# A change to a kernel

A Trainium2 kernel in Tile for eight cores. Each change is traced through the code before it is run; then its result is given, and at the end why.

## The inputs

From the reference program:

~~~python
kernel_name = 'mk_prb_d1_jaxref_r8_53a8ca'
_drawn_inputs = setup_float32
def setup_float32(seed: int=0):
    np.random.seed(seed)
    _w = jnp.asarray
    def _L0_attn_setup():
        import math
        import jax, jax.numpy as jnp
        import numpy as np
        B, T, C, H = (1, 512, 128, 16)
        HD = C // H
        def get_slopes(n):
            def pow2(n):
                start = 2 ** (-2 ** (-(math.log2(n) - 3)))
                return [start * start ** i for i in range(n)]
            if math.log2(n).is_integer():
                return pow2(n)
            cp2 = 2 ** math.floor(math.log2(n))
            return pow2(cp2) + get_slopes(2 * cp2)[0::2][:n - cp2]
        key = jax.random.key(0)
        ks = jax.random.split(key, 5)
        x = jax.random.normal(ks[0], (B, T, C), dtype=jnp.float32)
        mk = lambda k: 0.02 * jax.random.normal(k, (C, C), dtype=jnp.float32)
        return {'x': x, 'Wq': mk(ks[1]), 'bq': jnp.zeros((C,), jnp.float32), 'Wk': mk(ks[2]), 'bk': jnp.zeros((C,), jnp.float32), 'Wv': mk(ks[3]), 'bv': jnp.zeros((C,), jnp.float32), 'Wo': 0.02 / math.sqrt(24) * jax.random.normal(ks[4], (C, C), dtype=jnp.float32), 'bo': jnp.zeros((C,), jnp.float32)}
    _L0_attn_in = _L0_attn_setup()
    def _L0_ffn_setup():
        import jax, jax.numpy as jnp
        import numpy as np
        D_MODEL = 128
        HIDDEN = 512
        NUM_EXPERTS = 8
        TOP_K = 2
        DEPTH = 12
        DEPTH_SCALE = 1.0 / np.sqrt(DEPTH)
        key = jax.random.key(0)
        k_x, k_r, k_g, k_u, k_d = jax.random.split(key, 5)
        s_in = 1.0 / np.sqrt(D_MODEL)
        s_hid = 1.0 / np.sqrt(HIDDEN)
        return {'x': jax.random.normal(k_x, (2, 256, D_MODEL), dtype=jnp.float32), 'Wr': jax.random.normal(k_r, (D_MODEL, NUM_EXPERTS), dtype=jnp.float32) * s_in, 'Wg': jax.random.normal(k_g, (NUM_EXPERTS, D_MODEL, HIDDEN), dtype=jnp.float32) * s_in, 'Wu': jax.random.normal(k_u, (NUM_EXPERTS, D_MODEL, HIDDEN), dtype=jnp.float32) * s_in, 'Wd': jax.random.normal(k_d, (NUM_EXPERTS, HIDDEN, D_MODEL), dtype=jnp.float32) * s_hid}
    _L0_ffn_in = _L0_ffn_setup()
    _d = {'L0_attn_x': _L0_attn_in['x'], 'L0_attn_Wq': _L0_attn_in['Wq'], 'L0_attn_bq': _L0_attn_in['bq'], 'L0_attn_Wk': _L0_attn_in['Wk'], 'L0_attn_bk': _L0_attn_in['bk'], 'L0_attn_Wv': _L0_attn_in['Wv'], 'L0_attn_bv': _L0_attn_in['bv'], 'L0_attn_Wo': _L0_attn_in['Wo'], 'L0_attn_bo': _L0_attn_in['bo'], 'L0_ffn_Wr': _L0_ffn_in['Wr'], 'L0_ffn_Wg': _L0_ffn_in['Wg'], 'L0_ffn_Wu': _L0_ffn_in['Wu'], 'L0_ffn_Wd': _L0_ffn_in['Wd']}
    _x0 = _d['L0_attn_x']
    _d['L0_attn_x'] = jax.random.normal(jax.random.fold_in(jax.random.key(0), 1), (4, 1024, 128), dtype=_x0.dtype)
    del _x0
    return _d
def setup_float32(seed=0):
    import zlib
    import numpy as np
    out = dict(_drawn_inputs(seed))
    spreads = {'L0_attn_bq': (0.0, 0.8),
     'L0_attn_bk': (0.0, 0.8),
     'L0_attn_bv': (0.0, 0.8),
     'L0_attn_bo': (0.0, 0.1)}
    factors = {'L0_attn_Wq': 8.0, 'L0_attn_Wk': 8.0, 'L0_attn_Wv': 8.0, 'L0_attn_Wo': 8.0}
    for name, (base, spread) in spreads.items():
        noise = np.random.default_rng([zlib.crc32(name.encode()), seed]).standard_normal(out[name].shape)
        drawn = base * np.exp(spread * noise) if base else spread * noise
        out[name] = jnp.asarray(drawn.astype(out[name].dtype))
    for name, factor in factors.items():
        out[name] = (out[name] * factor).astype(out[name].dtype)
    return out
def setup_inputs():
    return {k: jnp.asarray(v).astype(jnp.bfloat16) for k, v in setup_float32(0).items()}
~~~

## The kernel

This version passes the check below.

~~~python
import contextlib
import math
import ml_dtypes
import numpy as np
import concourse.bass as bass
from concourse import mybir
BF = mybir.dt.bfloat16
F32 = mybir.dt.float32
U32 = mybir.dt.uint32
AF = mybir.ActivationFunctionType
ALU = mybir.AluOpType
AX = mybir.AxisListType
NH = 16
HD = 8
SC = 1.0 / math.sqrt(8.0)
CAP = 192
HC = CAP // 2
NBF = ml_dtypes.bfloat16
RMIN = 1e-30
RMAX = 1e25
BIG = 1e36
def input_shard_spec():
    return {"L0_attn_x": (("core_a", "core_b"), None, None)}
def _f32cols(a):
    a = np.ascontiguousarray(a.astype(np.float32))
    return a.view(np.uint16).view(NBF)
def _consts():
    slopes = np.array([2.0 ** (-0.5 * (i + 1)) for i in range(NH)], np.float64) * math.sqrt(8.0)
    s_hi = slopes.astype(NBF)
    s_mid = (slopes - s_hi.astype(np.float64)).astype(NBF)
    cc = np.zeros((4, 1024 + 512), NBF)
    k = np.arange(1024)
    q = 2 * np.arange(512)
    for o, v in ((0, k), (1024, q)):
        cc[0, o : o + len(v)] = 1.0
        cc[1, o : o + len(v)] = (v // 8) * 8 - 1024
        cc[2, o : o + len(v)] = v % 8 + 1
        cc[3, o : o + len(v)] = 1.0
    lw = np.zeros((3, 2, 2, 8, 16), NBF)
    for h in range(8):
        for g in range(2):
            a, b = s_hi[8 * g + h], s_mid[8 * g + h]
            lw[0, 1, g, h, 8:10] = 1.0
            lw[1, 1, g, h, 10:12] = 1.0
            lw[2, 1, g, h, 12:15] = 1.0
            lw[2, 0, g, h, 8:12] = np.array([a, b, a, b])
            lw[0:2, 0, g, h, 12] = -a
    lc = np.concatenate([lw.reshape(3, 512), cc[1:4]], axis=1)
    hx = np.zeros((128, 8, 128), NBF)
    for h in range(8):
        hx[16 * h : 16 * h + 16, h] = 1.0
    st = np.zeros((128, CAP + 256), NBF)
    st[:, 0:CAP] = np.arange(CAP)[None, :]
    o = CAP
    st[:, o : o + 128] = (np.arange(128)[:, None] < np.arange(128)[None, :]).astype(np.float32)
    st[:, o + 128 : o + 256] = 1.0
    s2 = np.zeros((128, 8 + 8 + 32), np.float32)
    s2[:, 0:8] = np.arange(8)[None, :]
    s2[:, 8:16] = np.arange(8)[None, :] * CAP
    s2[:, 16:24] = (256 * np.arange(4)[:, None] + np.arange(2)[None, :]).reshape(1, 8) + 2 * np.arange(128)[:, None]
    dyn = np.zeros((2, 128, 64 + 4), NBF)
    for hb in range(2):
        p = np.arange(128)[:, None]
        c = np.arange(64)[None, :]
        dyn[hb, :, 0:64] = np.where(p <= 2 * c + hb, 0.0, -1e30)
        dyn[hb, :, 64:68] = _f32cols(np.tile(np.array([[1.0 - hb, float(hb)]]), (128, 1)))
    fm = np.zeros((2, 128, 1792 + 960), NBF)
    p = np.arange(128)[:, None]
    for hb in range(2):
        fm[hb, :, 0:1792] = np.where(np.arange(1792)[None, :] - 768 <= 2 * p + hb, 0.0, -1e38)
        fm[hb, :, 1792:] = np.where(p <= 2 * (np.arange(960)[None, :] - 448) + hb, 0.0, -1e38)
    return lc, hx, np.eye(128).astype(NBF), st, s2, dyn, fm
def kernel(tc, ins, outs):
    nc = tc.nc
    x = ins["L0_attn_x"]
    out = outs[0]
    lc_np, hx_np, id_np, st_np, s2_np, dyn_np, fm_np = _consts()
    lc_d = nc.inline_tensor(lc_np, name="lc_const")
    hx_d = nc.inline_tensor(hx_np, name="hx_const")
    id_d = nc.inline_tensor(id_np, name="id_const")
    st_d = nc.inline_tensor(st_np, name="st_const")
    s2_d = nc.inline_tensor(s2_np, name="s2_const")
    dyn_d = nc.inline_tensor(dyn_np, name="dyn_const")
    fm_d = nc.inline_tensor(fm_np, name="fm_const")
    zdr = tc.dram_tile([1024, 128], BF, name="zdr")
    tdr = tc.dram_tile([8 * CAP, 1], U32, name="tdr")
    with (
        tc.sbuf_pool(name="cst", bufs=1) as cst,
        tc.sbuf_pool(name="wk", bufs=4) as wk,
        tc.psum_pool(name="ps", bufs=1) as ps,
    ):
        nc.scalar.preload_act_table_set("natural_log_exp_and_others")
        x_sb = cst.tile([128, 2, 4, 128], BF, name="x_sb")
        xv = x[0].rearrange("(a p i) c -> p a i c", a=2, i=4)
        nc.sync.dma_start(out=x_sb[:, 0], in_=xv[:, 0])
        warm = cst.tile([128, 512], BF, name="warm")
        wk_p = cst.tile([128, 2, 8, 16], BF, name="wk_p")
        wq_p = cst.tile([128, 2, 2, 8, 16], BF, name="wq_p")
        lc = cst.tile([4, 512 + 1536], BF, name="lc")
        lw = lc[:, 0:512].rearrange("o (n g h d) -> o n g h d", n=2, g=2, h=8)
        cc = lc[:, 512:2048]
        epsb = cst.tile([128, 1], F32, name="epsb")
        va = [cst.tile([128, 4, 16, 10], BF, name=f"va{a}") for a in range(2)]
        ph = [cst.tile([128, 16, 128], BF, name=f"ph{k}") for k in range(2)]
        nc.vector.memset(lc[0:1, 0:512], 0.0)
        nc.vector.memset(warm[:], 0.0)
        nc.vector.memset(lc[0:1, 512:2048].bitcast(U32), 0x3F803F80)
        nc.vector.memset(epsb[:], -0.5)
        eps5 = cst.tile([128, 1], F32, name="eps5")
        nc.vector.memset(eps5[:], 1e-5)
        nc.vector.memset(wk_p[:], 0.0)
        nc.vector.memset(wq_p[:], 0.0)
        wps = ps.tile([128, 512], F32, name="wps", tag="gu", bufs=4)
        def keep_warm(k):
            for _ in range(k):
                nc.tensor.matmul(wps[:], warm[:, 0:128], warm[:], start=True, stop=True)
        wqkv = cst.tile([128, 3, 128], BF, name="wqkv")
        ident_t = cst.tile([128, 128], BF, name="ident_t")
        ident = ident_t[:]
        hx = cst.tile([128, 8, 128], BF, name="hx")
        for n, k in enumerate(("bq", "bk")):
            nc.scalar.dma_start(out=lw[0:1, n, :, :, 0:8], in_=ins["L0_attn_" + k][:].rearrange("(o g h d) -> o g h d", o=1, g=2, h=8), allow_slow_non_contiguous=True)
        nc.sync.dma_start(out=lc[1:4], in_=lc_d[:, :])
        nc.gpsimd.dma_start(out=wqkv[:, 1, :], in_=ins["L0_attn_Wk"][:, :])
        pid = nc.gpsimd.partition_id()
        dyn = cst.tile([128, 68], BF, name="dyn")
        nc.gpsimd.dma_start(out=dyn[:], in_=dyn_d[bass.ds(pid % 2, 1), :, :].rearrange("o p f -> p (o f)"))
        nc.sync.dma_start(out=ident, in_=id_d[:, :])
        nc.scalar.dma_start(out=x_sb[:, 1], in_=xv[:, 1])
        nc.sync.dma_start(out=wqkv[:, 0, :], in_=ins["L0_attn_Wq"][:, :])
        nc.sync.dma_start(out=hx[:], in_=hx_d[:, :, :])
        nc.sync.dma_start(out=wqkv[:, 2, :], in_=ins["L0_attn_Wv"][:, :])
        for a in range(2):
            nc.gpsimd.memset(va[a][:, :, :, 8:9], 1.0)
        for k in range(2):
            nc.gpsimd.memset(ph[k][:, :, 0:64], 0.0)
        cmask = dyn[:, 0:64]
        sel = dyn[:, 64:68].bitcast(F32)
        st = cst.tile([128, st_np.shape[1]], BF, name="st")
        nc.sync.dma_start(out=st[:], in_=st_d[:, :])
        iota = st[:, 0:CAP]
        tri = st[:, CAP : 128 + CAP]
        ones = st[:, 128 + CAP : 256 + CAP]
        one_row = st[0:1, 128 + CAP : 129 + CAP]
        wr = cst.tile([128, 8], BF, name="wr")
        nc.sync.dma_start(out=wr[:], in_=ins["L0_ffn_Wr"][:, :])
        s2 = cst.tile([128, s2_np.shape[1]], F32, name="s2")
        nc.sync.dma_start(out=s2[:], in_=s2_d[:, :])
        iota8 = s2[:, 0:8]
        ecap = s2[:, 8:16]
        row = cst.tile([128, 4, 2], U32, name="row")
        sidx0 = cst.tile([HC, 16], U32, name="sidx0")
        nc.gpsimd.memset(sidx0[:], 1024)
        wg = cst.tile([128, 8, 512], BF, name="wg")
        wu = cst.tile([128, 8, 512], BF, name="wu")
        wd = cst.tile([128, 8, 4, 128], BF, name="wd")
        bvr = cst.tile([1, 128], BF, name="bvr")
        nc.sync.dma_start(out=bvr[:], in_=ins["L0_attn_bv"][:].rearrange("(o c) -> o c", o=1))
        xq_res = cst.tile([128, 4, 128], BF, name="xq_res")
        x2 = x[0].rearrange("(t p two) c -> two p t c", two=2, p=128)
        wo = cst.tile([128, 128], BF, name="wo")
        bo = cst.tile([128, 128], BF, name="bo")
        gv = ins["L0_ffn_Wg"][:, :, :].rearrange("e p f -> p e f")
        uv = ins["L0_ffn_Wu"][:, :, :].rearrange("e p f -> p e f")
        dv = ins["L0_ffn_Wd"][:, :, :].rearrange("e (k p) c -> p e k c", p=128)
        for e in range(0, 8, 2):
            nc.sync.dma_start(out=wg[:, e : e + 2, :], in_=gv[:, e : e + 2, :])
            nc.sync.dma_start(out=wu[:, e : e + 2, :], in_=uv[:, e : e + 2, :])
            if e == 0:
                nc.sync.dma_start(out=wo[:], in_=ins["L0_attn_Wo"][:, :])
            for ee in (e, e + 1):
                nc.sync.dma_start(out=wd[:, ee], in_=dv[:, ee])
            if e == 0:
                nc.sync.dma_start(out=bo[:], in_=ins["L0_attn_bo"][:].rearrange("(o c) -> o c", o=1).broadcast_to([128, 128]))
        wr2 = cst.tile([128, 2, 8], BF, name="wr2")
        id2 = cst.tile([128, 2, 128], BF, name="id2")
        nc.sync.dma_start(out=zdr[:, :].rearrange("(p k) c -> p (k c)", p=128), in_=warm[:].rearrange("p (o c) -> p o c", o=1).broadcast_to([128, 2, 512]))
        nc.sync.dma_start(out=tdr[:, :].rearrange("(p q) o -> p (q o)", p=HC), in_=sidx0[:])
        stats = cst.tile([128, 8, 6], F32, name="stats")
        mv = [cst.tile([128, 4, 2], F32, name=f"mv{a}") for a in range(2)]
        rstd = [cst.tile([128, 4], F32, name=f"rstd{a}") for a in range(2)]
        lnv = [cst.tile([128, 4], F32, name=f"lnv{a}") for a in range(2)]
        xn = cst.tile([128, 8, 128], BF, name="xn")
        xT = [cst.tile([128, 512], BF, name=f"xT{a}") for a in range(2)]
        kT = [cst.tile([128, 2, 512], BF, name=f"kT{a}") for a in range(2)]
        qs = [cst.tile([128, 2, 256], BF, name=f"qs{a}") for a in range(2)]
        qpad = [[cst.tile([128, 8, 128], BF, name=f"qpad{g}_{t}") for t in range(4)] for g in range(2)]
        kps, qps, xps, vps = {}, {}, {}, {}
        def consts(a, parts="kq"):
            tg = dict(tag="s", bufs=3) if a == 0 else dict(tag="gu", bufs=4)
            if "k" in parts:
                kps[a] = [ps.tile([128, 512], F32, name="kp", **tg) for _ in range(2)]
            if "q" in parts:
                qps[a] = ps.tile([128, 2, 256], F32, name="qp", tag="gu", bufs=4)
            for g in range(2 if "k" in parts else 0):
                nc.tensor.matmul(kps[a][g][:], lw[:, 1, g].rearrange("o h d -> o (h d)"), cc[:, 512 * a : 512 * a + 512], start=True, stop=False, skip_group_check=True)
            for g in range(2 if "q" in parts else 0):
                nc.tensor.matmul(qps[a][:, g, :], lw[:, 0, g].rearrange("o h d -> o (h d)"), cc[:, 1024 + 256 * a : 1280 + 256 * a], start=(g == 0), stop=False, skip_group_check=True)
        def bn(a, lo, hi):
            for i in range(lo, hi):
                nc.vector.bn_stats(stats[:, 4 * a + i, :], x_sb[:, a, i, :])
        def aggr(a):
            for i in range(4):
                nc.vector.bn_aggr(mv[a][:, i, :], stats[:, 4 * a + i, :])
        def rs0():
            nc.scalar.activation(lnv[0][:], mv[0][:, :, 1], AF.Ln, bias=eps5[:])
            nc.scalar.activation(rstd[0][:], lnv[0][:], AF.Exp, scale=-0.5)
        def rs(a):
            nc.gpsimd.tensor_scalar_add(lnv[a][:], mv[a][:, :, 1], 1e-5)
            nc.gpsimd.tensor_tensor(rstd[a][:], lnv[a][:], epsb[:].broadcast_to([128, 4]), ALU.pow)
        def scale_x(a, eng):
            for i in range(4):
                eng.tensor_scalar(xn[:, 4 * a + i, :], x_sb[:, a, i, :], mv[a][:, i, 0:1], rstd[a][:, i : i + 1], ALU.subtract, ALU.mult)
        def flip(a):
            xps[a] = ps.tile([128, 4, 128], BF, name="xT_ps", tag="o" if a == 0 else "gu", bufs=1 if a == 0 else 4)
            for i in range(4):
                nc.tensor.transpose(xps[a][:, i, :], xn[:, 4 * a + i, :], ident)
        def flip2(a, cp):
            cp(xT[a][:].rearrange("c (p i) -> c i p", i=4), xps[a][:])
        def proj_k(a):
            for g in range(2):
                nc.tensor.matmul(kps[a][g][:], wk_p[:, g].rearrange("p h d -> p (h d)"), xT[a][:], start=False, stop=True, skip_group_check=True)
        def proj_q(a):
            ev = xT[a][:].rearrange("p (j two) -> p two j", two=2)
            for g in range(2):
                for par in range(2):
                    nc.tensor.matmul(qps[a][:, g, :], wq_p[:, par, g].rearrange("p h d -> p (h d)"), ev[:, par, :], start=False, stop=(par == 1), skip_group_check=True)
        def proj_v(a):
            vps[a] = ps.tile([128, 4, 128], F32, name="vp", tag="gu", bufs=4)
            for i in range(4):
                nc.tensor.matmul(vps[a][:, i, :], xT[a][:, 128 * i : 128 * i + 128], wqkv[:, 2, :], start=True, stop=True)
        def evac_k(a, g, cp):
            cp(kT[a][:, g, :], kps[a][g][:])
        def evac_q(a):
            nc.vector.tensor_copy(qs[a][:], qps[a][:])
        def evac_v(a):
            nc.scalar.copy(va[a][:, :, :, 0:8], vps[a][:].rearrange("p i (h d) -> p i h d", d=8))
        def pad(eng, g, t):
            q = qs[t // 2][:, g, 128 * (t % 2) : 128 * (t % 2) + 128]
            eng.tensor_tensor(qpad[g][t][:], q.rearrange("p (o q) -> p o q", o=1).broadcast_to([128, 8, 128]), hx[:], ALU.mult)
        bvc = cst.tile([128, 1], F32, name="bvc")
        resid = cst.tile([128, 4, 128], F32, name="resid")
        lg = cst.tile([128, 4, 8], F32, name="lg")
        mx = cst.tile([128, 4, 8], F32, name="mx")
        ix = cst.tile([128, 4, 8], U32, name="ix")
        ixf = cst.tile([128, 4, 2], F32, name="ixf")
        oh = cst.tile([128, 4, 2, 8], F32, name="oh")
        sm = cst.tile([128, 4, 8], BF, name="sm")
        posm = cst.tile([128, 4, 8], F32, name="posm")
        ww = cst.tile([128, 4, 2], F32, name="ww")
        mo = [None] * 4
        xn_own = cst.tile([128, 4, 128], BF, name="xn_own")
        pm = cst.tile([128, 8, 4, CAP], BF, name="pm")
        xg = cst.tile([128, 8, CAP], BF, name="xg")
        yg = cst.tile([128, 4, 2, 128], BF, name="yg")
        base = cst.tile([128, 4, 8], F32, name="base")
        slot = cst.tile([128, 4, 2], F32, name="slot")
        slidx = cst.tile([128, 4, 2], U32, name="slidx")
        sidx = cst.tile([HC, 8, 2], U32, name="sidx")
        def route1():
            lg_ps = ps.tile([128, 4, 8], F32, name="lg_ps", tag="gu", bufs=4)
            xo_ps = ps.tile([128, 4, 128], F32, name="xo_ps", tag="gu", bufs=4)
            for t in range(4):
                ev = xT[t // 2][:, 256 * (t % 2) : 256 * (t % 2) + 256].rearrange("p (j two) -> p two j", two=2)
                for par in range(2):
                    nc.tensor.matmul(lg_ps[:, t, :], ev[:, par, :], wr2[:, par, :], start=(par == 0), stop=(par == 1))
            for t in range(4):
                ev = xT[t // 2][:, 256 * (t % 2) : 256 * (t % 2) + 256].rearrange("p (j two) -> p two j", two=2)
                for par in range(2):
                    nc.tensor.matmul(xo_ps[:, t, :], ev[:, par, :], id2[:, par, :], start=(par == 0), stop=(par == 1))
            nc.vector.tensor_copy(lg[:], lg_ps[:])
            for t in range(4):
                nc.vector.max(mx[:, t, :], lg[:, t, :])
            for t in range(4):
                nc.vector.max_index(ix[:, t, :], mx[:, t, :], lg[:, t, :])
            nc.vector.tensor_copy(ixf[:], ix[:, :, 0:2])
            i8b = iota8.rearrange("p (a b e) -> p a b e", a=1, b=1).broadcast_to([128, 4, 2, 8])
            ixb = ixf[:].rearrange("p t (k o) -> p t k o", o=1).broadcast_to([128, 4, 2, 8])
            nc.vector.tensor_tensor(oh[:], i8b, ixb, ALU.is_equal)
            nc.vector.tensor_tensor(sm[:], oh[:, :, 0, :], oh[:, :, 1, :], ALU.add)
            nc.vector.tensor_copy(xn_own[:], xo_ps[:])
        def route2():
            cum = ps.tile([128, 4, 8], F32, name="cum", tag="gu", bufs=4)
            for t in range(4):
                nc.tensor.matmul(cum[:, t, :], tri, sm[:, t, :], start=True, stop=(t == 0))
                for t2 in range(t):
                    nc.tensor.matmul(cum[:, t, :], ones, sm[:, t2, :], start=False, stop=(t2 == t - 1))
            nc.vector.scalar_tensor_tensor(posm[:], sm[:], -1024.0, cum[:], ALU.mult, ALU.add)
            nc.vector.tensor_scalar_add(posm[:], posm[:], 1024.0)
            ecb = ecap.rearrange("p (a e) -> p a e", a=1).broadcast_to([128, 4, 8])
            nc.vector.tensor_tensor(base[:], cum[:], ecb, ALU.add)
        dl = cst.tile([128, 4], F32, name="dl")
        ex = cst.tile([128, 4], F32, name="ex")
        dn = cst.tile([128, 4], F32, name="dn")
        def route4():
            nc.vector.tensor_tensor(dl[:], mx[:, :, 1], mx[:, :, 0], ALU.subtract)
        def route5():
            nc.scalar.activation(ex[:], dl[:], AF.Exp)
        def route3():
            bb = base[:].rearrange("p t (k e) -> p t k e", k=1).broadcast_to([128, 4, 2, 8])
            nc.vector.tensor_tensor(oh[:], oh[:], bb, ALU.mult)
            nc.vector.tensor_reduce(slot[:], oh[:], AX.X, ALU.add)
            nc.vector.tensor_scalar_min(slot[:], slot[:], float(8 * CAP - 1))
            nc.vector.tensor_copy(slidx[:], slot[:])
            nc.vector.tensor_copy(row[:].rearrange("p t k -> p (t k)"), s2[:, 16:24])
        def invert():
            ws = []
            for t in range(4):
                for k in range(2):
                    i = nc.gpsimd.indirect_dma_start(out=tdr[:, :], out_offset=bass.IndirectOffsetOnAxis(ap=slidx[:, t, k : k + 1], axis=0), in_=row[:, t, k : k + 1], in_offset=None)
                    for prev in ws:
                        tc.declare_no_dep(i.ins, prev.ins, reason="every choice of a token has a slot of its own")
                    ws.append(i)
            i = nc.sync.dma_start(out=sidx[:].rearrange("p e j -> p (e j)"), in_=tdr[:, :].rearrange("(q p) o -> p (q o)", p=HC), allow_slow_non_contiguous=True)
            for prev in ws:
                tc.add_manual_dep(i.ins, prev.ins.name, mybir.DependencyInfo(mybir.DependencyClass.Sync, mybir.DependencyReason.DATA), reason="all slots")
        late = [
            lambda: check_route(),
            lambda: nc.vector.tensor_scalar_add(dn[:], ex[:], 1.0),
            lambda: nc.vector.reciprocal(dn[:], dn[:]),
            lambda: nc.vector.tensor_scalar_mul(ww[:, :, 0], dn[:], float(0.5 / math.sqrt(12.0))),
            lambda: nc.vector.tensor_tensor(ww[:, :, 1], ww[:, :, 0], ex[:], ALU.mult),
        ]
        def build(e, t):
            nc.vector.tensor_scalar(pm[:, e, t, :], iota, posm[:, t, e : e + 1], None, ALU.is_equal)
        gps, yps = {}, {}
        def gather(e):
            gp = ps.tile([128, 2 * CAP], F32, name="gp", tag="gu", bufs=4)
            for ee in range(2):
                for t in range(4):
                    nc.tensor.matmul(gp[:, CAP * ee : CAP * ee + CAP], xn_own[:, t, :], pm[:, e + ee, t, :], start=(t == 0), stop=(t == 3))
            gps[e] = gp
        def gather2(e):
            gp = gps.pop(e)
            nc.vector.tensor_copy(xg[:, e : e + 2, :], gp[:, 0 : 2 * CAP].rearrange("p (k f) -> p k f", k=2))
        hs, gus, sgs = {}, {}, {}
        def chunk_mm(e, m):
            gu = ps.tile([128, 2, CAP], F32, name="gu", tag="gu", bufs=4)
            nc.tensor.matmul(gu[:, 0, :], wg[:, e, 128 * m : 128 * m + 128], xg[:, e, :], start=True, stop=True)
            nc.tensor.matmul(gu[:, 1, :], wu[:, e, 128 * m : 128 * m + 128], xg[:, e, :], start=True, stop=True)
            gus[(e, m)] = gu
        def chunk_act(e, m):
            gu = gus.pop((e, m))
            th = wk.tile([128, CAP], BF, name="th", tag="th", bufs=4)
            nc.scalar.activation(th[:], gu[:, 0, :], AF.Tanh, scale=0.5)
            sg = wk.tile([128, CAP], BF, name="sg", tag="sg", bufs=4)
            nc.vector.scalar_tensor_tensor(sg[:], th[:], 1.0, gu[:, 0, :], ALU.add, ALU.mult)
            sgs[(e, m)] = (sg, gu)
        def chunk_mul(e, m):
            sg, gu = sgs.pop((e, m))
            hh = wk.tile([128, CAP], BF, name="hh", tag="hh", bufs=10)
            nc.vector.tensor_tensor(hh[:], sg[:], gu[:, 1, :], ALU.mult)
            hs[(e, m)] = hh
        def down(e):
            yp = ps.tile([HC, 2, 128], F32, name="yp", tag="gu", bufs=4)
            for j in range(2):
                for m in range(4):
                    nc.tensor.matmul(yp[:, j, :], hs[(e, m)][:, HC * j : HC * j + HC], wd[:, e, m, :], start=(m == 0), stop=(m == 3))
            yps[e] = yp
        def down2(e):
            yp = yps.pop(e)
            ys = wk.tile([HC, 2, 128], BF, name="ys", tag="ys", bufs=8)
            nc.vector.tensor_copy(ys[:], yp[:])
            for j in range(2):
                i = nc.gpsimd.indirect_dma_start(out=zdr[:, :], out_offset=bass.IndirectOffsetOnAxis(ap=sidx[:, e, j : j + 1], axis=0), in_=ys[:, j, :], in_offset=None, bounds_check=1023, oob_is_err=False)
                for prev in scat:
                    tc.declare_no_dep(i.ins, prev.ins, reason="every row has one expert slot")
                scat.append(i)
        scat = []
        order = [1, 0, 3, 2]
        last_t = order[-1]
        def fetch():
            i = nc.sync.dma_start(out=yg[:], in_=zdr[:, :].rearrange("(t p k) c -> p t (k c)", t=4, p=128).rearrange("p t (k c) -> p t k c", k=2))
            for prev in scat:
                tc.add_manual_dep(i.ins, prev.ins.name, mybir.DependencyInfo(mybir.DependencyClass.Sync, mybir.DependencyReason.DATA), reason="all rows")
        fs = {}
        evs = [cst.tile([128, 8, 128], BF, name=f"every{t}") for t in range(4)]
        fins = [cst.tile([128, 128], BF, name=f"fin{t}") for t in range(4)]
        ov = out.rearrange("b (t p two) c -> t p b (two c)", two=2, p=128)
        exch = {}
        coll = contextlib.ExitStack()
        def open_exchange():
            c = coll.enter_context(tc.collective(replica_groups=[list(range(8))], shared_outs=[ev[:] for ev in evs], sems=4))
            for t, sem in zip(order, c.sems):
                exch[t] = (c, sem)
        def store(t, ev, eng):
            return eng.dma_start(out=ov[t], in_=ev.rearrange("p (b two) c -> p b (two c)", two=2))
        def send(t):
            c, sem = exch[t]
            c.remote_dma_broadcast_einops(evs[t][:], fins[t][:], remote_sem=sem, repeat="R p f -> S p R f")
            if t == last_t:
                for q, eng in zip(order, (nc.scalar, nc.scalar, nc.scalar, nc.sync)):
                    receive(q, eng)
                coll.close()
        def receive(t, eng):
            c, sem = exch[t]
            c.wait_inc(sem, 16, acquire=[evs[t][:]])
            i = store(t, evs[t][:], eng)
            if t == order[2]:
                tc.add_manual_dep(i.ins, exch["fin"].ins.name, mybir.DependencyInfo(mybir.DependencyClass.Sync, mybir.DependencyReason.DATA), reason="after the last exchange")
        ul = []
        for t in order:
            us = [("d", 2 * t, g, hh) for g in range(2) for hh in range(2)] + [("h", 2 * t + 1, g, None) for g in range(2)]
            us += [("f", i, g, hh) for i in range(2 * t) for g in range(2) for hh in range(2)]
            for n, u in enumerate(us):
                ul.append((t, n == 0, n == len(us) - 1) + u)
        cm = cmask.rearrange("p (o c) -> p o c", o=1)
        st_s, st_p, st_o = {}, {}, {}
        def emit_s(n):
            t, first, last, kind, i, g, hh = ul[n]
            s = ps.tile([128, 512], F32, name="s", tag="s", bufs=3)
            st_s[n] = s
            kt = kT[i // 4][:, g, 128 * (i % 4) : 128 * (i % 4) + 128]
            if kind == "h":
                nc.tensor.matmul(s[:], kt, qpad[g][t][:, :, 64:128], start=True, stop=False)
                nc.tensor.matmul(s[:], ident, cm.broadcast_to([128, 8, 64]), start=False, stop=True)
            else:
                if kind == "d":
                    nc.tensor.matmul(s[:].rearrange("p (h q) -> p h q", h=4)[:, :, 0:64], ident, cm.broadcast_to([128, 4, 64]), start=True, stop=False, skip_group_check=True)
                nc.tensor.matmul(s[:], kt, qpad[g][t][:, 4 * hh : 4 * hh + 4, :], start=(kind == "f"), stop=True, skip_group_check=True)
        def emit_exp(n):
            t, first, last, kind, i, g, hh = ul[n]
            s = st_s.pop(n)
            if kind == "h":
                p = ph[(t + g) % 2] if False else ph[t % 2][:, 8 * g : 8 * g + 8, :]
                nc.scalar.activation(p[:, :, 64:128], s[:].rearrange("p (h q) -> p h q", h=8), AF.Exp, scale=SC)
            else:
                p = wk.tile([128, 4, 128], BF, name="p", tag="p", bufs=8)
                nc.scalar.activation(p[:], s[:].rearrange("p (h q) -> p h q", h=4), AF.Exp, scale=SC)
            st_p[n] = p
        def emit_pv(n):
            t, first, last, kind, i, g, hh = ul[n]
            if first:
                st_o[t] = ps.tile([128, 16, 9], F32, name="o", tag="o")
            o = st_o[t]
            p = st_p.pop(n)
            for h in range(8 if kind == "h" else 4):
                hd = 8 * g + h if kind == "h" else 8 * g + 4 * hh + h
                nc.tensor.matmul(o[:, hd, :], p[:, h, :], va[i // 4][:, i % 4, hd, 0:9], start=(first and h == 0), stop=True, skip_group_check=True)
        fin_q = []
        flags = cst.tile([128, 96], BF, name="flags")
        bad = cst.tile([128, 128], BF, name="bad")
        big = cst.tile([128, 128], BF, name="big")
        half = cst.tile([128, 16], BF, name="half")
        nc.gpsimd.memset(flags[:], 0.0)
        nc.gpsimd.memset(bad[:], 0.0)
        nc.gpsimd.memset(big[:], BIG)
        def check_route():
            nc.vector.scalar_tensor_tensor(flags[:, 64:96], posm[:].rearrange("p t e -> p (t e)"), CAP - 0.5, sm[:].rearrange("p t e -> p (t e)"), ALU.is_lt, ALU.not_equal)
        def check_sums(t, rec):
            r = rec[:].rearrange("p h o -> p (h o)")
            nc.vector.tensor_scalar(half[:], r, RMAX, 0.5, ALU.is_le, ALU.max)
            dst = bad[:, 0:16] if t == last_t else flags[:, 16 * t : 16 * t + 16]
            nc.vector.scalar_tensor_tensor(dst, r, RMIN, half[:], ALU.is_ge, ALU.not_equal)
        def fold():
            nc.vector.tensor_reduce(bad[:, 16:17], flags[:], AX.X, ALU.max)
        def finish(t):
            o = st_o.pop(t)
            rec = wk.tile([128, 16, 1], F32, name="rec", tag="rec", bufs=2)
            nc.vector.reciprocal(rec[:], o[:, :, 8:9])
            on = wk.tile([128, 16, 8], BF, name="on", tag="on", bufs=2)
            nc.vector.tensor_tensor(on[:], o[:, :, 0:8], rec[:].broadcast_to([128, 16, 8]), ALU.mult)
            check_sums(t, rec)
            box = {}
            def f1():
                oT_ps = ps.tile([128, 128], BF, name="oT_ps", tag="gu", bufs=4)
                nc.tensor.transpose(oT_ps[:], on[:].rearrange("p h d -> p (h d)"), ident)
                oT = wk.tile([128, 128], BF, name="oT", tag="oT", bufs=2)
                nc.vector.tensor_scalar_add(oT[:], oT_ps[:], bvc[:])
                box["oT"] = oT
            def f2():
                f_ps = ps.tile([128, 128], F32, name="f_ps", tag="gu", bufs=4)
                if t == last_t:
                    nc.tensor.matmul(f_ps[:], big[:], bad[:], start=True, stop=False)
                nc.tensor.matmul(f_ps[:], box["oT"][:], wo[:], start=(t != last_t), stop=True)
                if t != last_t:
                    fs[t] = cst.tile([128, 128], F32, name=f"fs{t}")
                    nc.vector.tensor_tensor(fs[t][:], f_ps[:], resid[:, t, :], ALU.add)
                else:
                    fs[t] = f_ps
            fin_q.extend([f1, f2])
            return f1, f2
        def combine():
            def first(t):
                mo[t] = cst.tile([128, 128], F32, name=f"mo{t}")
                base_t = fs[t][:] if t != last_t else resid[:, t, :]
                nc.vector.scalar_tensor_tensor(mo[t][:], yg[:, t, 0, :], ww[:, t, 0:1], base_t, ALU.mult, ALU.add)
            def second(t):
                nc.vector.scalar_tensor_tensor((fins if t != last_t else mo)[t][:], yg[:, t, 1, :], ww[:, t, 1:2], mo[t][:], ALU.mult, ALU.add)
                if t != last_t:
                    send(t)
            first(order[0])
            for q in range(4):
                if q < 3:
                    first(order[q + 1])
                second(order[q])
        n_units = len(ul)
        FIRST = 16
        slot_of = []
        for c in range(32):
            slot_of.append(FIRST + c)
        by_slot = {}
        def at(n, f):
            by_slot.setdefault(n, []).append(f)
        chunks = {}
        for c in range(32):
            chunks.setdefault(slot_of[c], []).append((c // 4, c % 4))
        for e in range(8):
            at(slot_of[4 * e + 3] + 3, lambda e=e: down(e))
            at(slot_of[4 * e + 3] + (3 if e == 7 else 4), lambda e=e: down2(e))
        m_end = slot_of[31] + 4
        at(m_end, fetch)
        for pr in range(1, 4):
            lo, hi = slot_of[8 * (pr - 1)], slot_of[8 * pr] - 3
            items = [(2 * pr + ee, t) for ee in range(2) for t in range(4)]
            if pr == 3:
                lo, hi = lo - 2, hi - 2
            for q, it in enumerate(items):
                at(lo + q * (hi - lo) // 8, lambda it=it: build(*it))
            at(slot_of[8 * pr] - 3, lambda pr=pr: gather(2 * pr))
            at(slot_of[8 * pr] - 2, lambda pr=pr: gather2(2 * pr))
        at(n_units - 14, open_exchange)
        at(n_units - 10, combine)
        at(n_units - 12, fold)
        def misc_pe():
            bvc_ps = ps.tile([128, 1], F32, name="bvc_ps", tag="gu", bufs=4)
            nc.tensor.matmul(bvc_ps[:], bvr[:], one_row, start=True, stop=True)
            nc.vector.tensor_copy(bvc[:], bvc_ps[:])
        at(5, lambda: [nc.gpsimd.tensor_tensor(resid[:, t, :], xq_res[:, t, :], bo[:], ALU.add) for t in range(4)])
        for t in range(0):
            nc.gpsimd.tensor_tensor(resid[:, t, :], xq_res[:, t, :], bo[:], ALU.add)
        act, dve = nc.scalar.copy, nc.vector.tensor_copy
        at(0, lambda: scale_x(1, nc.vector))
        at(1, lambda: flip(1))
        at(2, lambda: flip2(1, dve))
        at(3, route1)
        at(4, lambda: consts(1, "q"))
        at(5, lambda: proj_q(1))
        at(7, route2)
        at(12, lambda: [consts(1, "k"), proj_k(1)])
        for ee in range(2):
            for t in range(4):
                at(8 + (4 * ee + t) // 3, lambda ee=ee, t=t: build(ee, t))
        at(14, lambda: evac_k(1, 0, dve))
        at(15, lambda: evac_k(1, 1, dve))
        at(10, lambda: proj_v(1))
        at(9, lambda: evac_q(1))
        at(11, lambda: evac_v(1))
        at(12, lambda: gather(0))
        at(12, route4)
        at(13, lambda: gather2(0))
        for g in range(2):
            at(12, lambda g=g: pad(nc.gpsimd, g, 3))
            at(18, lambda g=g: pad(nc.gpsimd, g, 2))
        at(13, route5)
        at(13, route3)
        at(14, invert)
        at(15, misc_pe)
        for q, f in enumerate(late):
            at(30 + 2 * q, f)
        E = mybir.EngineType
        with tc.manual_schedule(engines={E.PE, E.Activation, E.DVE, E.Pool}):
            pvn = 0
            keep_warm(9)
            bn(0, 0, 4)
            aggr(0)
            rs0()
            nc.scalar.preload_act_table_set("exp_and_others")
            nc.vector.tensor_copy(wk_p[:, :, :, 0:8], wqkv[:, 1, :].rearrange("p (g h d) -> p g h d", g=2, h=8))
            scale_x(0, nc.vector)
            flip(0)
            flip2(0, act)
            consts(0)
            keep_warm(1)
            for par in range(2):
                nc.vector.tensor_scalar_mul(wq_p[:, par, :, :, 0:8], wqkv[:, 0, :].rearrange("p (g h d) -> p g h d", g=2, h=8), sel[:, par : par + 1])
            bn(1, 0, 4)
            aggr(1)
            for par in range(2):
                nc.gpsimd.tensor_scalar_mul(id2[:, par, :], ident, sel[:, par : par + 1])
            rs(1)
            proj_q(0)
            evac_q(0)
            proj_k(0)
            evac_k(0, 0, act)
            pad(nc.vector, 0, 1)
            evac_k(0, 1, act)
            pad(nc.vector, 1, 1)
            nc.gpsimd.dma_start(out=xq_res[:], in_=x2[bass.ds(pid % 2, 1)].rearrange("o p t c -> (o p) t c"))
            for par in range(2):
                nc.gpsimd.tensor_scalar_mul(wr2[:, par, :], wr[:], sel[:, par : par + 1])
            for g in range(2):
                pad(nc.gpsimd, g, 0)
            proj_v(0)
            evac_v(0)
            emit_s(0)
            emit_s(1)
            for n in range(n_units):
                if n + 2 < n_units:
                    emit_s(n + 2)
                while pvn <= n - 2 and not (ul[pvn][1] and pvn > 0 and pvn > n - 4):
                    emit_pv(pvn)
                    if ul[pvn][2]:
                        finish(ul[pvn][0])
                        for q in range(2):
                            at(n + 2 + 2 * q, lambda: fin_q.pop(0)())
                    pvn += 1
                for c in chunks.get(n, []):
                    chunk_mm(*c)
                emit_exp(n)
                for c in chunks.get(n - 1, []):
                    chunk_act(*c)
                for f in by_slot.get(n, []):
                    f()
                for c in chunks.get(n - 1, []):
                    chunk_mul(*c)
            while pvn < n_units:
                emit_pv(pvn)
                pvn += 1
            while fin_q:
                fin_q.pop(0)()
            finish(last_t)
            while fin_q:
                fin_q.pop(0)()
            exch["fin"] = nc.vector.tensor_tensor(fins[last_t][:], fs[last_t][:], mo[last_t][:], ALU.add)
        send(last_t)
        seen = cst.tile([1, 8, 17], F32, name="seen")
        nseen = cst.tile([1, 1], F32, name="nseen")
        redo = cst.tile([1, 1], U32, name="redo")
        nc.vector.tensor_scalar(seen[:], evs[last_t][0:1, :, 0:17], BIG / 10, None, ALU.is_lt)
        nc.vector.tensor_reduce(nseen[:], seen[:].rearrange("p r c -> p (r c)"), AX.X, ALU.min)
        nc.vector.tensor_scalar(redo[:], nseen[:], 0.5, None, ALU.is_lt)
        again = nc.values_load(redo[0:1, 0:1], min_val=0, max_val=1)
        with tc.If(again != 0, preferred_fallthrough_block=False):
            with tc.sbuf_pool(name="fb", bufs=1) as fb:
                fm = fb.tile([128, 1792 + 960], BF, name="fm")
                nc.gpsimd.dma_start(out=fm[:], in_=fm_d[bass.ds(pid % 2, 1), :, :].rearrange("o p f -> p (o f)"))
                qf = fb.tile([128, 2, 32, 128], BF, name="qf")
                kf = fb.tile([128, 2, 1024], BF, name="kf")
                vf = fb.tile([128, 8, 16, 9], BF, name="vf")
                for g in range(2):
                    for t in range(4):
                        nc.vector.tensor_copy(qf[:, g, 8 * t : 8 * t + 8, :], qpad[g][t][:])
                for a in range(2):
                    nc.vector.tensor_copy(kf[:, :, 512 * a : 512 * a + 512], kT[a][:])
                    nc.vector.tensor_copy(vf[:, 4 * a : 4 * a + 4, :, :], va[a][:, :, :, 0:9])
                rm = fb.tile([128, 2, 32], F32, name="rm")
                with tc.For_i(0, 32) as i:
                    for g in range(2):
                        sb = fb.tile([128, 1024], F32, name="sb", tag="sb", bufs=2)
                        for a in range(2):
                            s = ps.tile([128, 512], F32, name="s", tag="s", bufs=3)
                            nc.tensor.matmul(s[:], qf[:, g, bass.ds(i, 1), :].rearrange("p o q -> p (o q)"), kf[:, g, 512 * a : 512 * a + 512], start=True, stop=True)
                            nc.vector.tensor_tensor(sb[:, 512 * a : 512 * a + 512], s[:], fm[:, bass.ds((3 - i // 8) * 256 + 512 * a, 512)], ALU.add)
                        nc.vector.tensor_reduce(rm[:, g, bass.ds(i, 1)], sb[:], AX.X, ALU.max)
                for g in range(2):
                    for t in range(4):
                        rmt = rm[:, g, 8 * t : 8 * t + 8]
                        mm = fb.tile([128, 8, 16], BF, name="mm", tag="mm", bufs=2)
                        nc.vector.memset(mm[:], 0.0)
                        nc.vector.tensor_scalar_mul(mm[:, :, 13], rmt, -1.0)
                        nc.vector.scalar_tensor_tensor(mm[:, :, 14], rmt, -1.0, mm[:, :, 13], ALU.mult, ALU.subtract)
                        m_ps = ps.tile([128, 128], BF, name="m_ps", tag="gu", bufs=4)
                        nc.tensor.transpose(m_ps[:], mm[:].rearrange("p h d -> p (h d)"), ident)
                        mt = fb.tile([128, 128], BF, name="mt", tag="mt", bufs=2)
                        nc.vector.tensor_copy(mt[:], m_ps[:])
                        mh = fb.tile([128, 8, 128], BF, name="mh", tag="mh", bufs=2)
                        nc.vector.tensor_tensor(mh[:], mt[:].rearrange("p (o q) -> p o q", o=1).broadcast_to([128, 8, 128]), hx[:], ALU.mult)
                        qft = qf[:, g, 8 * t : 8 * t + 8, :]
                        nc.vector.tensor_tensor(qft, qft, mh[:], ALU.add)
                xqf = fb.tile([128, 512], BF, name="xqf")
                for a in range(2):
                    ev = xT[a][:].rearrange("p (j two) -> p two j", two=2)
                    xqa = xqf[:, 256 * a : 256 * a + 256]
                    nc.vector.tensor_scalar_mul(xqa, ev[:, 0, :], sel[:, 0:1])
                    nc.vector.scalar_tensor_tensor(xqa, ev[:, 1, :], sel[:, 1:2], xqa, ALU.mult, ALU.add)
                oh2 = fb.tile([128, 4, 2, 8], F32, name="oh2")
                cb = fb.tile([128, 4, 8], F32, name="cb")
                acc = fb.tile([128, 4, 128], F32, name="acc")
                nc.vector.tensor_tensor(oh2[:], iota8.rearrange("p (a b e) -> p a b e", a=1, b=1).broadcast_to([128, 4, 2, 8]), ixf[:].rearrange("p t (k o) -> p t k o", o=1).broadcast_to([128, 4, 2, 8]), ALU.is_equal)
                for t in range(4):
                    nc.vector.tensor_scalar_mul(cb[:, t, :], oh2[:, t, 0, :], ww[:, t, 0:1])
                    nc.vector.scalar_tensor_tensor(cb[:, t, :], oh2[:, t, 1, :], ww[:, t, 1:2], cb[:, t, :], ALU.mult, ALU.add)
                nc.vector.tensor_copy(acc[:], resid[:])
                with tc.For_i(0, 8) as e:
                    hd = []
                    for m in range(4):
                        gps2 = ps.tile([128, 512], F32, name="g2", tag="gu", bufs=4)
                        ups2 = ps.tile([128, 512], F32, name="u2", tag="gu", bufs=4)
                        nc.tensor.matmul(gps2[:], wg[:, bass.ds(e, 1), 128 * m : 128 * m + 128].rearrange("p o f -> p (o f)"), xqf[:], start=True, stop=True)
                        nc.tensor.matmul(ups2[:], wu[:, bass.ds(e, 1), 128 * m : 128 * m + 128].rearrange("p o f -> p (o f)"), xqf[:], start=True, stop=True)
                        th = fb.tile([128, 512], BF, name="th2", tag="th2", bufs=2)
                        nc.scalar.activation(th[:], gps2[:], AF.Tanh, scale=0.5)
                        nc.vector.scalar_tensor_tensor(th[:], th[:], 1.0, gps2[:], ALU.add, ALU.mult)
                        hh = fb.tile([128, 512], BF, name="hh2", tag="hh2", bufs=5)
                        nc.vector.tensor_tensor(hh[:], th[:], ups2[:], ALU.mult)
                        hd.append(hh)
                    y2 = ps.tile([128, 4, 128], F32, name="y2", tag="gu", bufs=4)
                    for t in range(4):
                        for m in range(4):
                            nc.tensor.matmul(y2[:, t, :], hd[m][:, 128 * t : 128 * t + 128], wd[:, bass.ds(e, 1), m, :].rearrange("p o c -> p (o c)"), start=(m == 0), stop=(m == 3))
                    for t in range(4):
                        nc.vector.scalar_tensor_tensor(acc[:, t, :], y2[:, t, :], cb[:, t, bass.ds(e, 1)], acc[:, t, :], ALU.mult, ALU.add)
                fo = fb.tile([128, 4, 128], BF, name="fo")
                oa = fb.tile([128, 4, 16, 9], F32, name="oa")
                nc.vector.memset(oa[:], 0.0)
                with tc.For_i(0, 32) as n:
                    o2 = ps.tile([128, 16, 9], F32, name="o2", tag="o")
                    for g in range(2):
                        for hh in range(2):
                            s = ps.tile([128, 512], F32, name="s", tag="s", bufs=3)
                            zm = fm[:, bass.ds((n // 8) * 128 + 2240 - (n % 8) * 64, 128)]
                            nc.tensor.matmul(s[:], ident, zm.rearrange("p (o q) -> p o q", o=1).broadcast_to([128, 4, 128]), start=True, stop=False)
                            nc.tensor.matmul(s[:], kf[:, g, bass.ds((n % 8) * 128, 128)], qf[:, g, bass.ds((n // 8) * 8 + 4 * hh, 4), :], start=False, stop=True)
                            p2 = fb.tile([128, 4, 128], BF, name="p2", tag="p2", bufs=2)
                            nc.scalar.activation(p2[:], s[:].rearrange("p (h q) -> p h q", h=4), AF.Exp, scale=SC)
                            for h in range(4):
                                hd = 8 * g + 4 * hh + h
                                nc.tensor.matmul(o2[:, hd, :], p2[:, h, :], vf[:, bass.ds(n % 8, 1), hd, :].rearrange("p o d -> p (o d)"), start=(hd == 0), stop=True, skip_group_check=True)
                    oat = oa[:, bass.ds(n // 8, 1), :, :].rearrange("p o h d -> p (o h) d")
                    nc.vector.tensor_tensor(oat, oat, o2[:], ALU.add)
                for t in range(4):
                    rec = fb.tile([128, 16, 1], F32, name="rec2", tag="rec2", bufs=2)
                    nc.vector.reciprocal(rec[:], oa[:, t, :, 8:9])
                    on = fb.tile([128, 16, 8], BF, name="on2", tag="on2", bufs=2)
                    nc.vector.tensor_tensor(on[:], oa[:, t, :, 0:8], rec[:].broadcast_to([128, 16, 8]), ALU.mult)
                    oT_ps = ps.tile([128, 128], BF, name="oT_ps2", tag="gu", bufs=4)
                    nc.tensor.transpose(oT_ps[:], on[:].rearrange("p h d -> p (h d)"), ident)
                    oT = fb.tile([128, 128], BF, name="oT2", tag="oT2", bufs=2)
                    nc.vector.tensor_scalar_add(oT[:], oT_ps[:], bvc[:])
                    f_ps = ps.tile([128, 128], F32, name="f_ps2", tag="gu", bufs=4)
                    nc.tensor.matmul(f_ps[:], oT[:], wo[:], start=True, stop=True)
                    nc.vector.tensor_tensor(fo[:, t, :], f_ps[:], acc[:, t, :], ALU.add)
                ef = fb.tile([128, 8, 512], BF, name="ef")
                with tc.collective(replica_groups=[list(range(8))], shared_outs=[ef[:]], sems=1) as c:
                    (recv,) = c.sems
                    c.remote_dma_broadcast_einops(ef[:], fo[:].rearrange("p t c -> p (t c)"), remote_sem=recv, repeat="R p f -> S p R f")
                    c.wait_inc(recv, 16, acquire=[ef[:]])
                for t in range(4):
                    ev = fb.tile([128, 8, 128], BF, name=f"ef{t}")
                    nc.vector.tensor_copy(ev[:], ef[:, :, 128 * t : 128 * t + 128])
                    nc.sync.dma_start(out=ov[t], in_=ev[:].rearrange("p (b two) c -> p b (two c)", two=2))
~~~

## The check

Each version is built for the chip and then run in the instruction-level simulator with its race detector on. The run must end, and the outputs must be finite and agree with the reference within bounds. A version can fail by a data race, a semaphore race, a deadlock, NaN or inf, wrong values, a read of memory that it has not written, or a refusal by the build. The simulator fills memory that was never written with NaN and refuses most reads of bytes that still belong to an earlier tile. Tile gives a tile its slot at its first write; tiles of one tag take their slots in the order in which the code first writes them, while other ready work may be reordered; a deadlock over slots is found when the kernel is built.

## Change 1, to the kernel above

~~~diff
--- before.py
+++ after.py
@@ -495,7 +495,7 @@
                     first(order[q + 1])
                 second(order[q])
         n_units = len(ul)
-        FIRST = 16
+        FIRST = 17
         slot_of = []
         for c in range(32):
             slot_of.append(FIRST + c)
@@ -537,25 +537,25 @@
         at(4, lambda: consts(1, "q"))
         at(5, lambda: proj_q(1))
         at(7, route2)
-        at(12, lambda: [consts(1, "k"), proj_k(1)])
+        at(15, lambda: [consts(1, "k"), proj_k(1)])
         for ee in range(2):
             for t in range(4):
                 at(8 + (4 * ee + t) // 3, lambda ee=ee, t=t: build(ee, t))
-        at(14, lambda: evac_k(1, 0, dve))
-        at(15, lambda: evac_k(1, 1, dve))
+        at(16, lambda: evac_k(1, 0, dve))
+        at(17, lambda: evac_k(1, 1, dve))
         at(10, lambda: proj_v(1))
         at(9, lambda: evac_q(1))
         at(11, lambda: evac_v(1))
-        at(12, lambda: gather(0))
+        at(14, lambda: gather(0))
         at(12, route4)
-        at(13, lambda: gather2(0))
+        at(15, lambda: gather2(0))
         for g in range(2):
             at(12, lambda g=g: pad(nc.gpsimd, g, 3))
             at(18, lambda g=g: pad(nc.gpsimd, g, 2))
         at(13, route5)
         at(13, route3)
         at(14, invert)
-        at(15, misc_pe)
+        at(18, misc_pe)
         for q, f in enumerate(late):
             at(30 + 2 * q, f)
         E = mybir.EngineType
~~~

### Trace

1. The diff, hunk by hunk.
   - `FIRST` 16 → 17: moves all 32 expert chunks, plus `down`, `down2`, `fetch`, and the `build`/`gather`/`gather2` calls for pairs 1 to 3. Tags "gu", "th", "sg", "hh", "ys".
   - `consts(1, "k")`/`proj_k(1)` 12 → 15: two "gu" tiles `kp`.
   - `evac_k(1, 0)` 14 → 16 and `evac_k(1, 1)` 15 → 17: write `kT[1]`.
   - `gather(0)` 12 → 14 and `gather2(0)` 13 → 15: one "gu" tile `gp`, and `xg[:, 0:2]`.
   - `misc_pe` 15 → 18: "gu" tile `bvc_ps`, and `bvc`.
   - No shape, semaphore or access pattern changes.

2. The unit table, from `order = [1, 0, 3, 2]`. Each t has 4 "d" units, 2 "h" units and 2·t·4 "f" units.
   - t=1 has 14 units (0–13).
   - t=0 has 6 (14–19).
   - t=3 has 30 (20–49).
   - t=2 has 22 (50–71).
   - So `n_units` = 72. Trip n runs `emit_s(n + 2)`, the allowed `emit_pv` calls, `chunk_mm`, `emit_exp`, `chunk_act`, the `by_slot` functions, then `chunk_mul`.

3. `FIRST`. Do the experts still finish before their users?
   - `slot_of[c]` = 17 + c: the first chunk is at 17, a middle one (c=15) at 32, the last at 48.
   - `down(0)` is at 23 and `down2(0)` at 24. `down(7)` and `down2(7)` are both at 51, registered in that order. `chunk_mul` of chunk 31 runs at 49, before 51.
   - `m_end` = 52, so `fetch` follows the last scatter and sees the full `scat` list, with a Sync dependency on each entry. `combine` stays at 62.
   - The line `for prev in scat:` in `fetch` closes this.

4. The later gathers. Is every `pm` slice built before it is read?
   - Pair 1: lo = 17 and hi = 25 − 3 = 22. The last build is at 17 + 35//8 = 21, `gather(2)` at 22, `gather2(2)` at 23, and the first chunk of e=2 at 25.
   - Pair 3: lo = 33 − 2 = 31 and hi = 41 − 3 − 2 = 36. The last build is at 31 + 35//8 = 35, and `gather(6)` is at 38.
   - Both precede their readers.

5. `gather(0)` at 14 and `gather2(0)` at 15. Is `xg` ready for chunk 0?
   - `chunk_mm(0, 0)` is at 17 and reads `xg[:, 0, :]`, which `gather2(0)` writes at 15.
   - The builds of e=0 and 1 are at 8 + (0..7)//3 = 8, 9, 10, after `route2` at 7, which writes `posm`. `xn_own` is written at 3. Closed.

6. `kT[1]`. Does a score unit read it before the evacuation?
   - The first reader is unit 20, `("d", 6, 0, 0)` with i // 4 = 1. It is issued by `emit_s(20)` at the top of trip 18. `evac_k(1, 0, dve)` at 16 is earlier.
   - The first g=1 reader is unit 22, issued at trip 20, after `evac_k(1, 1, dve)` at 17.
   - `qpad[g][3]` is padded at 12 from `qs[1]`, which is evacuated at 9. Units 14–19 use i = 0 and 1 only, hence `kT[0]`. This margin is narrow but holds.

7. Can the "gu" rotation of four tie a knot?
   - First-write order around the change: `lg_ps`, `xo_ps` (3), `qp` (4), `cum` (7), `vp` (10), `gp` (14), `kp`, `kp` (15), `gu` for chunk 0 (17), `oT_ps` (17), `gu` for chunk 1 (18), `bvc_ps` (18).
   - Their last readers: `qp` 9, `cum` 7, `vp` 11, `gp` 15, `kp` 16 and 17.
   - The two `kp` tiles need the slots of `qp` and `cum`, already released. Chunk 0's `gu` needs `vp`'s (11). `oT_ps` needs `gp`'s (15). Chunk 1's `gu` needs the first `kp`'s (16). `bvc_ps` needs the second `kp`'s (17).
   - Every wait points to an instruction earlier in program order, so no cycle forms here.
   - The two matmul groups of `kp` start with `start=True` in tiles of their own, so the PSUM bank-clearing rule does not cross groups.

8. `misc_pe` at 18. Who reads `bvc`, and when first?
   - The only writer is `nc.vector.tensor_copy(bvc[:], bvc_ps[:])` inside `misc_pe`. `bvc = cst.tile([128, 1], F32, name="bvc")` has no memset.
   - The first reader is `nc.vector.tensor_scalar_add(oT[:], oT_ps[:], bvc[:])` in `f1` of `finish`.

9. When does the first `f1` run?
   - The loop condition is `pvn <= n - 2 and not (ul[pvn][1] and pvn > 0 and pvn > n - 4)`.
   - Unit 13 is the last of t=1 and not a first unit, so `emit_pv(13)` runs when 13 ≤ n − 2, at n = 15. Unit 14 is a first unit and holds the loop until 14 ≤ n − 4, at n = 18. It does not delay unit 13.
   - `ul[13][2]` is true, so `finish(1)` runs at n = 15 and `at(n + 2 + 2 * q, ...)` registers pops at 17 and 19.
   - `fin_q` holds `[f1, f2]`, so trip 17 pops `f1`.

10. Does the `bvc` write come before that read by another route?
    - `misc_pe` is now called in trip 18, one trip after `f1` at 17. In the old code it ran at 15.
    - Both the read and the write are Vector instructions, and the region is `tc.manual_schedule` with `E.DVE` among its engines. The program order on that queue is therefore the read, then the write. The Trainium skill's PSUM page calls the Vector queue strict FIFO, so the copy cannot overtake.
    - Tile derives dependencies from the accesses as traced: a read with no earlier writer gets no producer to wait on, and the later copy becomes a write after a read.
    - `bvc` has its own name in a `bufs=1` pool, so no earlier tile left a value under that name. The read at 17 meets bytes never written, on every schedule.

11. Later users of `bvc`. t=0's last unit is 19, so `finish(0)` is at 21 and its `f1` at 23, after 18. Those for t=3 and t=2, and the fallback, are later still. Only the first `f1`, for t=1, is hit. By the arithmetic alone, were the bytes merely NaN, they would pass through `oT` and `wo` into `fs[1]` and then the output. The unwritten read itself comes first.

12. Weighing. The expert timing, the `kT[1]` reads and the "gu" rotation all close. The moved `misc_pe` puts the sole write of `bvc` one trip after its first read, in fixed order on one engine. The expected failure is a read of never-written memory. NaN in an output or a build refusal are weaker alternatives for the same fault.

Verdict before the run: it reads memory that it has not written, or goes out of bounds (chance of passing: 3 in 100).

### Result

The version read memory that it had not written, or went out of bounds.

~~~text
concourse.bass_interp.WorkerFailure: Worker process crashed during simulation: 1 (exit code 1), 2 (exit code 1), 3 (exit code 1), 4 (exit code 1), 5 (exit code 1), 6 (exit code 1), 7 (exit code 1), 8 (exit code 1)
Worker 1 raised RuntimeError: Attempt to read data for sbuf tensor bvc_209 (id: 57) accessed memory that's uninitialized
(The other workers' errors are in this exception's `raised`, and on stderr.)
~~~

## Trying a fix

Steps 8 to 10 found this: `bvc_209` in Worker 1's message is `bvc`, first read by `f1` of t=1 in trip 17, while `misc_pe` writes it in trip 18. Trip 16 puts the write before that read and keeps `misc_pe` behind the moved `kp` tiles.

~~~diff
--- before.py
+++ after.py
@@ -556,5 +556,5 @@
         at(13, route3)
         at(14, invert)
-        at(18, misc_pe)
+        at(16, misc_pe)
         for q, f in enumerate(late):
             at(30 + 2 * q, f)
~~~

The `bvc` copy now precedes every `f1`. In the "gu" rotation of four, `bvc_ps` takes the slot of `vp` (last read 11), chunk 0's `gu` that of `gp` (15), `oT_ps` that of the first `kp` (16), chunk 1's `gu` that of `bvc_ps` (16), and chunk 2's `gu` that of the second `kp` (17). Each release is earlier in program order. The remaining risk is a fault elsewhere, hidden by the early stop. Chance of passing: 93 in 100.

The patched version passed the check.

The run confirms that `bvc` is written before its first read and shows no second fault; the patched version was not run on a chip. The patch cures the fault by program order: the `bvc` copy stands one trip before that read. It gives up two of the three trips by which `misc_pe` moved. `at(17, misc_pe)` would also precede that `f1`, being registered before the loop starts, but no run tested it.

## Why change 1 failed

The rule is that a tile's write must come before its first read. It comes from the code and the message: `bvc` has no memset, and no earlier writer stands in for `misc_pe`. Before the change, `at(15, misc_pe)` kept the write two trips ahead of the read.

A chip would be harmed too (not run): the code adds stale SBUF bytes, not the value bias, to the t=1 attention output.

The trace in hindsight. The trace's verdict was right. Step 9 decided it by placing the first `f1`, and step 10 set that against the moved `misc_pe` on the same Vector queue. Recounting gives the same 72 units, `down2(7)` at 51, `fetch` at 52, the last pair 3 build at 35 and the "gu" order of step 7. The failing run stopped at the read of `bvc`, so it does not confirm the order of `kT[1]`. The patched version keeps the moved `evac_k`, `consts` and `gather` lines and passes, though its `bvc_ps` takes its place in the "gu" order at trip 16, ahead of chunk 0's `gu`, instead of at 18. The trace named no second fault, and none showed.

To carry over. When a one-time setup step is moved to a later trip of a hand-scheduled loop, compute the trip of the first reader of each tile it writes, including readers that are registered while the loop runs, such as those `finish` adds to `fin_q` and the loop pops through `at`.
